# Two transformer layers: FFN, split-bf16 attention and a block-quantised FFN

A Trainium2 kernel in raw Bass, and a series of changes to it. Each change is traced through the code, then its result is given.

Each engine runs the same `program`, which steps through FFN, projection, attention and block-quantised FFN phases for two layers; semaphores carry every cross-engine dependency. In `ffn_phase` the INNER = 16 hidden columns are divided: ACT fills `h_sb` columns below HA, DVE fills HA to HP - 1 and folds the rest into `hsum`, and PE accumulates all of them into `bank[2 + par]` in two `pe_g` calls placed around `pe_s`. The q and k projections are split into three bf16 parts, saved to DRAM and reloaded by SP as stacked operands `qst` and `kst`, four slots deep. Attention runs a software pipeline of units: PE computes scores, DVE takes negated row maxima, PE transposes them in bank 3, ACT copies them out, and SP writes them back as three extra rows of `qst` so that `pe_shifted` yields shifted, masked scores. Semaphore counts are absolute over both layers, so most attention waits are formulas in `qd`, `slot` and `p`.

## The inputs

The reference program's inputs, by name, type and shape:

~~~text
L0_attn_x: float32 [8, 256, 128]
L0_attn_ocr_context: float32 [4, 256, 128]
L0_attn_Wq: float32 [128, 128]
L0_attn_bq: float32 [128]
L0_attn_Wk: float32 [128, 128]
L0_attn_bk: float32 [128]
L0_attn_Wv: float32 [128, 128]
L0_attn_bv: float32 [128]
L0_attn_Wo: float32 [128, 128]
L0_attn_bo: float32 [128]
L0_attn_ocr_bias: float32 [128]
L0_ffn_Win: float32 [128, 64]
L0_ffn_bin_: float32 [64]
L0_ffn_W1: float32 [64, 16]
L0_ffn_b1: float32 [64, 16]
L0_ffn_W2: float32 [64, 16]
L0_ffn_b2: float32 [64]
L0_ffn_Wout: float32 [64, 128]
L0_ffn_bout: float32 [128]
L1_attn_W_dq: float32 [64, 128]
L1_attn_W_uq: float32 [128, 64]
L1_attn_W_dkv: float32 [64, 128]
L1_attn_W_uk: float32 [128, 64]
L1_attn_W_uv: float32 [128, 64]
L1_attn_W_o: float32 [128, 128]
L1_ffn_w_gate: float32 [352, 128]
L1_ffn_w_up: float32 [352, 128]
L1_ffn_w_down: float32 [128, 352]
~~~

## The kernel

This version passes the check below. Parts that the changes do not touch are left out, as marked.

~~~python
import numpy as np
import concourse.bass as bass
from concourse import mybir
from contextlib import ExitStack
B, S, D = 8, 256, 128
P = 128
H, HD = 16, 8
NT = B * S // P
M, INNER = 64, 16
KVL, QL = 64, 64
FI = 352
BLK = 16
NPART = 3
NQK = NPART * NPART * HD
NST = NQK + NPART
EPS = 1e-5
BAND = 2
BAND_UNIT = 10.0
QSCALE = BAND_UNIT / HD ** 0.5
HH = H // 2
HA = 9
HP = 11
NEG = -1e30
ROUND = 1.5 * 2.0 ** 22
EXP_BITS = 0x7F800000
TIE_DOWN = 1.0 - 2.0 ** -22
PACKED = [("bin2", 1), ("w1", INNER), ("b1", INNER), ("w2", INNER), ("b2", 1), ("win", M), ("wout", D), ("bout", D),
          ("wqT", D), ("wkT", D), ("wvT", D), ("woT", D), ("bq", 1), ("ocr", 1), ("bk", 1), ("bv", D), ("bo", D),
          ("wuk", KVL), ("wuv", KVL), ("lwoT", D), ("wdn", FI)]
PACKED64 = [("wdq", D), ("wuqT", D), ("wdkv", D)]
PK_FFN = sum(w for _, w in PACKED[:8])
def build(nc, A, out_d):
    f32, bf16, i32 = mybir.dt.float32, mybir.dt.bfloat16, mybir.dt.int32
    ALU, ACT, AX = mybir.AluOpType, mybir.ActivationFunctionType, mybir.AxisListType
    ctx = ExitStack()
    sems = {}
    def sem(name):
        if name not in sems:
            sems[name] = ctx.enter_context(nc.semaphore(name))
        return sems[name]
    with ctx:
        def sb(name, shape, dt=f32):
            return ctx.enter_context(nc.sbuf_tensor(name, shape, dt))
        psum = ctx.enter_context(nc.psum_tensor("psum", [P, 8, 512], f32))
        bank = [psum[:, i] for i in range(8)]
        x = sb("x", [P, NT, D])
        ident = sb("ident", [P, P])
        identb = sb("identb", [P, P], bf16)
        bandm = sb("bandm", [P, P + BAND], bf16)
        bandm2 = sb("bandm2", [P, P + BAND], bf16)
        maskqk = sb("maskqk", [P, P], bf16)
        maskkq = sb("maskkq", [P, P], bf16)
# ... lines 53 to 58 left out
        def packed(tensor, layout, name):
            lo = sum(w for _, w in layout[:[k for k, _ in layout].index(name)])
            return tensor[:, lo:lo + dict(layout)[name]]
# ... lines 62 to 65 left out
        b2e = sb("b2e", [P, 1])
        dw2 = sb("dw2", [P, HP, P])
        hbout = sb("hbout", [P, D])
        wqT, wkT, wvT, woT, bq, ocr, bk, bv, bo = (packed(pk, PACKED, k) for k in ("wqT", "wkT", "wvT", "woT", "bq", "ocr", "bk", "bv", "bo"))
# ... lines 70 to 76 left out
        wk1 = sb("wk1", [D, D])
        wv1 = sb("wv1", [D, D])
        wgn = sb("wgn", [P, 3, D])
        wun = sb("wun", [P, 3, D])
        wgT = sb("wgT", [D, FI])
        wuT = sb("wuT", [D, FI])
        wdT = sb("wdT", [P, 3, D])
        def two(name, shape, dt=f32):
            return [sb(f"{name}{i}", shape, dt) for i in range(2)]
        stat = two("stat", [P, 4, 6])
        mv = two("mv", [P, 4, 2])
        carrier = sb("carrier", [P, 1])
        veps = two("veps", [P, 4])
        rstd = two("rstd", [P, 4])
        xn = two("xn", [P, 4, D])
        xT = two("xT", [D, 512])
        s_sb = two("s_sb", [P, 256])
        h_sb = two("h_sb", [P, INNER, 256])
        g_sb = two("g_sb", [P, 256])
        hv = two("hv", [P, 256])
        hsum = two("hsum", [P, 256])
        qk_f = [two("q_f", [D, 2, S]), two("k_f", [D, 2, S])]
        qk_r = [sb("q_r", [D, 2, S]), sb("k_r", [D, 2, S])]
        parts = [two("q_parts", [D, 2, NPART, S], bf16), two("k_parts", [D, 2, NPART, S], bf16)]
        q_dram = nc.dram_tensor("q_dram", (2, B, NPART, NPART, HD, H, S), bf16).ap()
        k_dram = nc.dram_tensor("k_dram", (2, B, NPART, HD, H, S), bf16).ap()
        v_all = sb("v_all", [P, NT, H, HD])
        v_b = two("v_b", [P, 2, H, 32])
        qst = [sb(f"qst{i}", [NST, HH, S], bf16) for i in range(4)]
        kst = [sb(f"kst{i}", [NST, HH, S], bf16) for i in range(4)]
        nm3 = two("nm3", [P, HH, 3])
        nm = two("nm", [P, HH, 2])
        nmr = sb("nmr", [P, HH * 2])
        nmb = sb("nmb", [P, NPART, HH * 2], bf16)
        nmp = two("nmp", [P, NPART, 32])
        nmT = two("nmT", [NPART * 32, P], bf16)
        pexp = [h_sb[0][:, 4 * i:4 * i + 4].rearrange("p (e a) c -> p e (a c)", e=2) for i in range(4)]
        ou = two("ou", [P, 2, 2, P])
        rsum = sb("rsum", [P, 2, HH, 1])
        o_sb = two("o_sb", [P, 2, H, HD])
        oT = sb("oT", [D, 2, P])
        def quant_buffers(tag, width):
            return {k: sb(f"{tag}_{k}", [P, width]) for k in "vptq"} | \
                   {k: sb(f"{tag}_{k}", [P, width // BLK]) for k in ("am", "sc0", "sc1", "rr", "rs")}
# ... lines 121 to 129 left out
        def wait(eng, name, value):
            if isinstance(value, int) and value <= 0:
                return
            eng.wait_ge(sem(name), value)
        def step(eng, which, ph, k):
            for name, v in ph["entry"].get((which, k), []):
                eng.wait_ge(sem(name), v)
            if which in ph:
                ph[which](eng, k + ph["first"], k % 2, lambda lag: 0 <= k - lag < ph["n"])
        def loop(eng, which, ph, lo, hi):
            if which in ph:
                with eng.Fori(lo // 2, hi // 2) as i:
                    ph[which](eng, 2 * i + ph["first"], 0, lambda lag: True)
                    ph[which](eng, 2 * i + (ph["first"] + 1), 1, lambda lag: True)
        def tiles(lo, n):
            return x[:, bass.ds(lo, n)]
# ... lines 146 to 166 left out
        def ln_pool(pool, nu, par, nt):
            pool.wait_ge(sem("ln_veps"), nu + 1)
            nc.gpsimd.tensor_tensor(rstd[par][:, 0:nt], veps[par][:, 0:nt], mhalf[:, 0:nt], ALU.pow).then_inc(sem("ln_rstd"), 1)
        def xT_pe(pe, nu, tu, par):
            pe.wait_ge(sem("ln_xn"), nu + 1)
            wait(pe, "xT_copied", tu)
            for t in range(4):
                last = nc.tensor.transpose(bank[0][:, t * P:(t + 1) * P], xn[par][:, t], ident[:])
            last.then_inc(sem("xT_ps"), 1)
        def xT_act(act, tu, par, reader, count):
            act.wait_ge(sem("xT_ps"), tu + 1)
            wait(act, reader, count)
            nc.scalar.activation(xT[par][:], bank[0], ACT.Copy).then_inc(sem("xT_copied"), 1)
        def bias_pool(pool, lo, nt, bias, ready, value, done):
            pool.wait_ge(sem(ready), value)
            nc.gpsimd.tensor_tensor(tiles(lo, nt), tiles(lo, nt), bias[:].unsqueeze(1).to_broadcast([P, nt, D]), ALU.add).then_inc(sem(done), 1)
        def ffn_phase(inst, nu0, tu0, x_ready, entry, quantise={}):
            f0 = 4 * inst
            def pe_s(pe, u, par):
                pe.wait_ge(sem("xT_copied"), u + (tu0 - f0) + 1)
                wait(pe, "f_s", u)
                nc.tensor.matmul(bank[1][0:M, 0:256], win[:], xT[par][:, 0:256], start=True, stop=True)
                nc.tensor.matmul(bank[1][M:P, 0:256], win[:], xT[par][:, 256:512], start=True, stop=True).then_inc(sem("f_sps"), 1)
            def pe_g(pe, u, par, js):
                if js[0] == 0:
                    wait(pe, "f_g", u - 1)
                for j in js:
                    if j < HA:
                        pe.wait_ge(sem("f_ha"), u * HA + (j + 1))
                    elif j < HP:
                        pe.wait_ge(sem("f_hd"), u * (HP - HA) + (j - HA + 1))
                    else:
                        pe.wait_ge(sem("f_sum"), (u + 1) * (INNER - HP))
                    last = nc.tensor.matmul(bank[2 + par][:, 0:256], dw2[:, j] if j < HP else ident[:],
                                            h_sb[par][:, j] if j < HP else hsum[par][:], start=(j == 0), stop=(j == HP))
                if js[-1] == HP:
                    last.then_inc(sem("f_gps"), 1)
            def pe_out(pe, u, par):
                pe.wait_ge(sem("f_g"), u + 1)
                wait(pe, "f_x", u - 1)
                for t in range(4):
                    r = slice(M * (t // 2), M * (t // 2) + M)
                    last = nc.tensor.matmul(bank[4 + 2 * par + t // 2][:, (t % 2) * P:(t % 2) * P + P], g_sb[par][r, (t % 2) * P:(t % 2) * P + P],
                                            wout[r, :], start=True, stop=True)
                last.then_inc(sem("f_ops"), 1)
            def pe_body(pe, k, par, there):
                if there(0):
                    xT_pe(pe, k + (nu0 - f0), k + (tu0 - f0), par)
                if there(2):
                    pe_out(pe, k - 2, par)
                if there(1):
                    pe_g(pe, k - 1, 1 - par, range(0, HP // 2))
                if there(0):
                    pe_s(pe, k, par)
                if there(1):
                    pe_g(pe, k - 1, 1 - par, range(HP // 2, HP + 1))
            def act_body(act, k, par, there):
                if there(0):
                    u = k
                    xT_act(act, u + (tu0 - f0), par, "f_sps", u - 1)
                    act.wait_ge(sem("f_sps"), u + 1)
                    wait(act, "f_gps", u - 1)
                    wait(act, "f_hv", (u - 1) * (INNER - HP))
                    nc.scalar.activation(s_sb[par][:], bank[1][:, 0:256], ACT.Identity, bias=bin2[:, 0:1]).then_inc(sem("f_s"), 1)
                    act.wait_ge(sem("f_s"), u + 1)
                    for j in range(HA):
                        nc.scalar.activation(h_sb[par][:, j], s_sb[par][:], ACT.Relu, bias=b1[:, j:j + 1], scale=w1[:, j:j + 1]).then_inc(sem("f_ha"), 1)
                if there(1):
                    u = k - 1
                    act.wait_ge(sem("f_gps"), u + 1)
                    wait(act, "f_ops", u - 1)
                    nc.scalar.activation(g_sb[1 - par][:], bank[3 - par][:, 0:256], ACT.Copy).then_inc(sem("f_g"), 1)
            def dve_hidden(dve, u, par):
                ns = INNER - HP
                dve.wait_ge(sem("f_s"), u + 1)
                wait(dve, "f_gps", u - 1)
                def hidden(out, j):
                    return nc.vector.tensor_scalar(out, s_sb[par][:], w1[:, j:j + 1], nb1[:, j:j + 1], ALU.mult, ALU.max)
                for i in range(ns):
                    j = HP + i
                    wait(dve, "f_sum", u * ns + (i - 1))
                    hidden(hv[i % 2][:], j).then_inc(sem("f_hv"), 1)
                    if i < HP - HA:
                        hidden(h_sb[par][:, HA + i], HA + i).then_inc(sem("f_hd"), 1)
                    if u in quantise:
                        for n in range(2 * i, min(2 * i + 2, STEPS)):
                            weight_step(dve, quantise[u], n)
                    dve.wait_ge(sem("f_hv"), u * ns + (i + 1))
                    if i == 0:
                        ins = nc.vector.tensor_scalar(hsum[par][:], hv[i % 2][:], w2[:, j:j + 1], b2e[:, 0:1], ALU.mult, ALU.add)
                    else:
                        dve.wait_ge(sem("f_sum"), u * ns + i)
                        ins = nc.vector.scalar_tensor_tensor(hsum[par][:], hv[i % 2][:], w2[:, j:j + 1], hsum[par][:], ALU.mult, ALU.add)
                    ins.then_inc(sem("f_sum"), 1)
            def dve_body(dve, k, par, there):
                if there(0):
# ... lines 263 to 282 left out
        NSAVE = 16 * 2 * (NPART + 1)
        def proj_phase(inst, nu0, tu0, x_ready, entry, prepare):
# ... lines 285 to 296 left out
            def saved(eng, u):
                wait(eng, f"p_dram{u % 2}", NSAVE * (u // 2 + 1))
# ... lines 299 to 312 left out
            def act_second(act, u, par, which, tag):
                act.wait_ge(sem(f"p_{tag}r"), u + 1)
                nc.scalar.activation(parts[which][par][:, :, 1], qk_r[which][:], ACT.Copy).then_inc(sem(f"p_{tag}2"), 1)
            def split_first(eng, ops, u, par, which, tag):
                eng.wait_ge(sem(f"p_{tag}f"), u + 1)
                wait(eng, f"p_{tag}parts", u)
                ops.tensor_tensor(qk_r[which][:], qk_f[which][par][:], parts[which][par][:, :, 0], ALU.subtract).then_inc(sem(f"p_{tag}r"), 1)
            def split_second(eng, ops, u, par, which, tag):
                eng.wait_ge(sem(f"p_{tag}2"), u + 1)
                ops.tensor_tensor(parts[which][par][:, :, 2], qk_r[which][:], parts[which][par][:, :, 1], ALU.subtract).then_inc(sem(f"p_{tag}parts"), 1)
            def sp_save(sp, u, par):
                sp.wait_ge(sem("p_qparts"), u + 1)
                sp.wait_ge(sem("p_kparts"), u + 1)
                for e in range(2):
                    el = bass.ds(2 * (u - p0) + e, 1)
                    for j in range(NPART):
                        sp.dma_start(q_dram[inst, el, :, j].rearrange("a i d h t -> (a d h) i t"), parts[0][par][:, e]).then_inc(sem(f"p_dram{par}"), 16)
                    sp.dma_start(k_dram[inst, el].rearrange("a j d h t -> (a d h) j t"), parts[1][par][:, e]).then_inc(sem(f"p_dram{par}"), 16)
# ... lines 331 to 347 left out
            def act_body(act, k, par, there):
                if there(1):
                    act_first(act, k - 1, 1 - par, 0, "q")
                    act_first(act, k - 1, 1 - par, 1, "k")
                if there(0):
                    xT_act(act, k + (tu0 - p0), par, "p_vps", k - 1)
                for n in prepare.get(k - p0, []):
                    act_prepared(act, n)
                if there(1):
                    act_second(act, k - 1, 1 - par, 0, "q")
                    act_second(act, k - 1, 1 - par, 1, "k")
# ... lines 359 to 368 left out
            def pool_body(pool, k, par, there):
                if there(2):
                    split_second(pool, nc.gpsimd, k - 2, par, 0, "q")
                if there(0):
                    ln_pool(pool, k + (nu0 - p0), par, 4)
                if there(1):
                    split_first(pool, nc.gpsimd, k - 1, 1 - par, 0, "q")
                if l0 and there(0):
                    bias_pool(pool, 4 * (k - p0), 4, bo, "ln_xn", k + (nu0 - p0) + 1, "p_xb")
            def sp_body(sp, k, par, there):
                if there(2):
                    sp_save(sp, k - 2, par)
            return dict(pe=pe_body, act=act_body, dve=dve_body, pool=pool_body, sp=sp_body, first=p0, n=4, entry=entry)
        PR = HH // 2
        NSTACK = 16 * (1 + NPART)
        NROW = 16 * NPART
        def attn_phase(inst):
            l0 = inst == 0
            q0 = 4 * inst
            b0 = 8 * inst
            def heads(slot):
                return HH * (slot % 2)
            def sp_stack(sp, qd, slot):
                bpar = slot // 2
                el = bass.ds(2 * (qd - q0) + bpar, 1)
                wait(sp, "a_pv", PR * 4 * qd + PR * (slot - 3))
                hs = slice(heads(slot), heads(slot) + HH)
                sp.dma_start(qst[slot][0:NQK], q_dram[inst, el, :, :, :, hs].rearrange("a i j d h t -> (a i j d) h t")).then_inc(sem(f"a_stack{slot}"), 16)
                for i in range(NPART):
                    r = slice(i * NPART * HD, (i + 1) * NPART * HD)
                    sp.dma_start(kst[slot][r], k_dram[inst, el, :, :, hs].rearrange("a j d h t -> (a j d) h t")).then_inc(sem(f"a_stack{slot}"), 16)
            def pool_vb(pool, qd, bpar):
                wait(pool, "a_pv", PR * 4 * qd + PR * (2 * bpar - 2))
                nc.gpsimd.tensor_copy(v_b[bpar][:, :, :, 0:HD], v_all[:, bass.ds(4 * (qd - q0) + 2 * bpar, 2)]).then_inc(sem("a_vb"), 1)
            def sp_rows(sp, qd, slot):
                sp.wait_ge(sem("a_nTc"), 4 * qd + (slot + 1))
                for i in range(NPART):
                    sp.dma_start(qst[slot][NQK + i:NQK + i + 1].rearrange("o h (t q) -> o h t q", q=P),
                                 nmT[slot % 2][32 * i:32 * i + 2 * HH, :]).then_inc(sem(f"a_row{slot}"), 16)
            def pe_scores(pe, qd, slot, p):
                if p == 0:
                    pe.wait_ge(sem(f"a_stack{slot}"), NSTACK * (qd + 1))
                for e in range(2):
                    h = 2 * p + e
                    wait(pe, "a_max", HH * 4 * qd + (HH * slot + h - 1))
                    ps = bank[e]
                    q, k = qst[slot][0:NQK, h], kst[slot][0:NQK, h]
                    if l0:
                        nc.tensor.matmul(ps[:, 0:S], q[:, 0:P], k[:, 0:S], start=True, stop=True)
                        last = nc.tensor.matmul(ps[:, S:2 * S], q[:, P:S], k[:, 0:S], start=True, stop=True)
                    else:
                        nc.tensor.matmul(ps[:, 0:P], q[:, 0:P], k[:, 0:P], start=True, stop=False)
                        nc.tensor.matmul(ps[:, 0:P], identb[:], maskqk[:], start=False, stop=True)
                        nc.tensor.matmul(ps[:, P:2 * P], q[:, P:S], k[:, 0:P], start=True, stop=True)
                        nc.tensor.matmul(ps[:, 2 * P:3 * P], q[:, P:S], k[:, P:S], start=True, stop=False)
                        last = nc.tensor.matmul(ps[:, 2 * P:3 * P], identb[:], maskqk[:], start=False, stop=True)
                    last.then_inc(sem("a_s"), 1)
            def pe_shifted(pe, qd, slot, p):
                if p == 0:
                    pe.wait_ge(sem(f"a_row{slot}"), NROW * (qd + 1))
                wait(pe, "a_exp", PR * 4 * qd + (PR * slot + p - 1))
                for e in range(2):
                    h = 2 * p + e
                    ps = bank[4 + 2 * (p % 2) + e]
                    q, k = qst[slot][:, h], kst[slot][:, h]
                    if l0:
                        nc.tensor.matmul(ps[:, 0:P + BAND], k[:, 0:P], q[:, 0:P + BAND], start=True, stop=False)
                        nc.tensor.matmul(ps[:, 0:P + BAND], identb[:], bandm[:], start=False, stop=True)
                        nc.tensor.matmul(ps[:, P + BAND:S], k[:, 0:P], q[:, P + BAND:S], start=True, stop=True)
                        nc.tensor.matmul(ps[:, S:S + P - BAND], k[:, P:S], q[:, 0:P - BAND], start=True, stop=True)
                        nc.tensor.matmul(ps[:, S + P - BAND:2 * S], k[:, P:S], q[:, P - BAND:S], start=True, stop=False)
                        last = nc.tensor.matmul(ps[:, S + P - BAND:2 * S], identb[:], bandm2[:], start=False, stop=True)
                    else:
                        nc.tensor.matmul(ps[:, 0:P], k[:, 0:P], q[:, 0:P], start=True, stop=False)
                        nc.tensor.matmul(ps[:, 0:P], identb[:], maskkq[:], start=False, stop=True)
                        nc.tensor.matmul(ps[:, P:S], k[:, 0:P], q[:, P:S], start=True, stop=True)
                        nc.tensor.matmul(ps[:, S:S + P], k[:, P:S], q[:, P:S], start=True, stop=False)
                        last = nc.tensor.matmul(ps[:, S:S + P], identb[:], maskkq[:], start=False, stop=True)
                last.then_inc(sem("a_t"), 1)
            def pe_values(pe, qd, slot, p):
                bpar = slot // 2
                if p == 0:
                    pe.wait_ge(sem("a_vb"), 2 * qd + (bpar + 1))
                    wait(pe, "a_ou", 4 * qd + slot)
                pe.wait_ge(sem("a_exp"), PR * 4 * qd + (PR * slot + p + 1))
                for e in range(2):
                    h = 2 * p + e
                    out = bank[2][32 * (h % 4):32 * (h % 4) + 32, (h // 4) * S:(h // 4 + 1) * S]
                    v = v_b[bpar][:, :, heads(slot) + h]
                    nc.tensor.matmul(out, v[:, 0], pexp[p][:, e, 0:S], start=True, stop=False)
                    if l0:
                        last = nc.tensor.matmul(out, v[:, 1], pexp[p][:, e, S:2 * S], start=False, stop=True)
                    else:
                        last = nc.tensor.matmul(out[:, P:S], v[:, 1], pexp[p][:, e, S:S + P], start=False, stop=True)
                last.then_inc(sem("a_pv"), 1)
            def pe_ouT(pe, qd, slot):
# ... lines 465 to 471 left out
                last.then_inc(sem("a_ouT"), 1)
            def pe_maxT(pe, qd, slot):
                pe.wait_ge(sem("a_nmp"), 4 * qd + (slot + 1))
                wait(pe, "a_nTc", 4 * qd + slot)
                wait(pe, "a_o", 4 * qd + (slot - 2))
                if l0 and slot % 2 == 0:
                    wait(pe, "a_y", 2 * qd + (slot // 2) - 1)
                nc.tensor.transpose(bank[3][0:NPART * 32, 0:P], nmp[slot % 2][:].rearrange("p i r -> p (i r)"), ident[:]).then_inc(sem("a_nT"), 1)
# ... lines 480 to 495 left out
            def act_maxT(act, qd, slot):
                act.wait_ge(sem("a_nT"), 4 * qd + (slot + 1))
                wait(act, f"a_row{(slot - 2) % 4}", NROW * (qd + (1 if slot >= 2 else 0)))
                nc.scalar.activation(nmT[slot % 2][:], bank[3][0:NPART * 32, 0:P], ACT.Copy).then_inc(sem("a_nTc"), 1)
            def act_ou(act, qd, slot):
                act.wait_ge(sem("a_pv"), PR * 4 * qd + PR * (slot + 1))
                wait(act, "a_ouT", 4 * qd + (slot - 1))
                nc.scalar.activation(ou[slot % 2][:].rearrange("p g t q -> p (g t q)"), bank[2], ACT.Copy).then_inc(sem("a_ou"), 1)
            def act_oT(act, qd, bpar):
                act.wait_ge(sem("a_oT"), 2 * qd + (bpar + 1))
                wait(act, "a_yps", 2 * qd + bpar)
                nc.scalar.activation(oT[:].rearrange("d t q -> d (t q)"), bank[3][:, 0:2 * P], ACT.Copy).then_inc(sem("a_oTc"), 1)
            def dve_max(dve, qd, slot, p):
                for e in range(2):
                    h = 2 * p + e
                    dve.wait_ge(sem("a_s"), HH * 4 * qd + (HH * slot + h + 1))
                    if l0:
                        nc.vector.tensor_reduce(nm[slot % 2][:, h], bank[e].rearrange("p (t k) -> p t k", t=2), AX.X, ALU.max,
                                                negate=True).then_inc(sem("a_max"), 1)
                    else:
                        nc.vector.tensor_reduce(nm3[slot % 2][:, h], bank[e][:, 0:3 * P].rearrange("p (t k) -> p t k", t=3), AX.X, ALU.max,
                                                negate=True).then_inc(sem("a_max"), 1)
            def dve_split(dve, qd, slot):
                u = 4 * qd + slot
                dve.wait_ge(sem("a_max"), HH * 4 * qd + HH * (slot + 1))
                if not l0:
                    nc.vector.tensor_copy(nm[slot % 2][:, :, 0], nm3[slot % 2][:, :, 0])
                    nc.vector.tensor_tensor(nm[slot % 2][:, :, 1], nm3[slot % 2][:, :, 1], nm3[slot % 2][:, :, 2], ALU.min).then_inc(sem("a_nm"), 1)
                    dve.wait_ge(sem("a_nm"), u - (4 * q0 - 1))
                m = nm[slot % 2][:].rearrange("p h t -> p (h t)")
                nc.vector.tensor_copy(nmb[:, 0], m).then_inc(sem("a_n1"), 1)
                dve.wait_ge(sem("a_n1"), u + 1)
                nc.vector.tensor_tensor(nmr[:], m, nmb[:, 0], ALU.subtract).then_inc(sem("a_n2"), 1)
                dve.wait_ge(sem("a_n2"), u + 1)
                nc.vector.tensor_copy(nmb[:, 1], nmr[:]).then_inc(sem("a_n3"), 1)
                dve.wait_ge(sem("a_n3"), u + 1)
                nc.vector.tensor_tensor(nmb[:, 2], nmr[:], nmb[:, 1], ALU.subtract).then_inc(sem("a_n4"), 1)
                dve.wait_ge(sem("a_n4"), u + 1)
                wait(dve, "a_nT", u - 1)
                nc.vector.tensor_copy(nmp[slot % 2][:, :, 0:2 * HH], nmb[:]).then_inc(sem("a_nmp"), 1)
            def dve_norm(dve, qd, slot):
                u = 4 * qd + slot
                dve.wait_ge(sem("a_ouT"), 4 * qd + (slot + 1))
                wait(dve, "a_o", u)
                ps = bank[3].rearrange("p (t h r) -> p t h r", t=2, h=HH)
                nc.vector.reciprocal(rsum[:], ps[:, :, :, HD:HD + 1]).then_inc(sem("a_rs"), 1)
                dve.wait_ge(sem("a_rs"), u + 1)
                if slot % 2 == 0:
                    if l0:
                        wait(dve, "a_oT", 2 * qd + slot // 2 - 1)
                    else:
                        wait(dve, "a_x", 2 * (qd - q0) + slot // 2 - 1)
                nc.vector.tensor_tensor(o_sb[slot // 2][:, :, heads(slot):heads(slot) + HH], ps[:, :, :, 0:HD],
                                        rsum[:].to_broadcast([P, 2, HH, HD]), ALU.mult).then_inc(sem("a_o"), 1)
            def dve_y(dve, qd, bpar):
                dve.wait_ge(sem("a_yps"), 2 * qd + (bpar + 1))
                xs = tiles(4 * (qd - q0) + 2 * bpar, 2)
                nc.vector.tensor_tensor(xs, bank[3][:, 0:2 * P].rearrange("p (t d) -> p t d", t=2), xs, ALU.add).then_inc(sem("a_y"), 1)
            def pool_x(pool, qd, bpar):
                pool.wait_ge(sem("a_o"), 4 * qd + (2 * bpar + 2))
                xs = tiles(4 * (qd - q0) + 2 * bpar, 2)
                nc.gpsimd.tensor_tensor(xs, xs, o_sb[bpar][:].rearrange("p t h d -> p t (h d)"), ALU.add).then_inc(sem("a_x"), 1)
            def neighbour(qd, slot, by):
                return (qd + (slot + by) // 4, (slot + by) % 4)
            def unit(eng, which, qd, slot, has_prev, has_1, has_2, has_3):
                prev, n1, n2, n3 = (neighbour(qd, slot, k) for k in (-1, 1, 2, 3))
                done = has_prev and slot % 2 == 0
                db = (prev[0], prev[1] // 2)
                if which == "sp":
                    if has_1:
                        sp_rows(eng, *n1)
                    if has_3:
                        sp_stack(eng, *n3)
                    return
                if which == "pool":
                    if slot % 2 == 0:
                        if has_2:
                            pool_vb(eng, n2[0], n2[1] // 2)
                        if done and not l0:
                            pool_x(eng, *db)
                    return
                for p in range(PR):
                    if which == "pe":
                        pe_shifted(eng, qd, slot, p)
                        if has_2:
# ... lines 581 to 583 left out
                        elif has_prev:
                            pe_values(eng, *prev, PR - 1)
                        if p == 0 and has_1:
                            pe_maxT(eng, *n1)
                        if p == 1 and has_prev:
                            if has_1:
                                eng.wait_ge(sem("a_nTc"), 4 * n1[0] + (n1[1] + 1))
                            pe_ouT(eng, *prev)
                        if p == 2 and done and l0:
                            pe_oT(eng, *db)
                        if p == 3 and done and l0:
                            pe_y(eng, *db)
                    if which == "act":
# ... lines 597 to 599 left out
                        if p == 0 and has_1:
                            act_maxT(eng, *n1)
                        if p == 2 and done and l0:
                            act_oT(eng, *db)
                    if which == "dve":
                        if has_2:
                            dve_max(eng, *n2, p)
                        if p == 1 and has_prev:
                            dve_norm(eng, *prev)
                if which == "dve":
                    if has_2:
                        dve_split(eng, *n2)
                    if done and l0:
                        dve_y(eng, *db)
            last = (q0 + 3, 3)
            def prefetch(eng, which):
                if which == "sp":
                    eng.wait_ge(sem("p_dram0"), NSAVE * (2 * inst + 1))
                    for slot in range(3):
                        sp_stack(eng, q0, slot)
            def front(eng, which):
                for name, v in {"pe": [("p_v", 4 * inst + 4), ("p_qf", 4 * inst + 4), ("p_kf", 4 * inst + 4)],
                                "pool": [("p_v", 4 * inst + 4)],
                                "sp": [("p_dram0", NSAVE * (2 * inst + 2)), ("p_dram1", NSAVE * (2 * inst + 2))]}.get(which, []):
                    eng.wait_ge(sem(name), v)
                for slot in range(2):
                    if which == "pe":
                        for p in range(PR):
                            pe_scores(eng, q0, slot, p)
                    if which == "dve":
                        for p in range(PR):
                            dve_max(eng, q0, slot, p)
                        dve_split(eng, q0, slot)
                if which == "sp":
                    sp_rows(eng, q0, 0)
                if which == "pe":
                    pe_maxT(eng, q0, 0)
                if which == "act":
                    act_maxT(eng, q0, 0)
                if which == "pool":
                    pool_vb(eng, q0, 0)
            def quad(eng, which, n, beside):
                if n == 0:
                    for slot in range(4):
                        unit(eng, which, q0, slot, slot > 0, True, True, True)
                elif n == 1:
                    with eng.Fori(q0 + 1, q0 + 3) as i:
                        for slot in range(4):
                            unit(eng, which, i, slot, True, True, True, True)
                else:
                    for slot in range(4):
                        beside(slot)
                        unit(eng, which, q0 + 3, slot, True, slot < 3, slot < 2, slot < 1)
            def back(eng, which):
                if which == "pe":
# ... lines 655 to 660 left out
                if l0:
                    if which == "pe":
                        pe_oT(eng, q0 + 3, 1)
                        pe_y(eng, q0 + 3, 1)
                    if which == "act":
                        act_oT(eng, q0 + 3, 1)
# ... lines 667 to 671 left out
        STEPS = 8
        def quant_step(dve, n, src, width, bf, tag, count, par):
            nb = width // BLK
            def blocks(t):
                return t.rearrange("p (b k) -> p b k", k=BLK)
# ... lines 677 to 699 left out
        def quant_v_pool(pool, src, width, bf, tag, count):
            nb = width // BLK
            pool.wait_ge(sem(f"{tag}3"), count)
            nc.gpsimd.tensor_tensor(bf["v"][:, 0:width].rearrange("p (b k) -> p b k", k=BLK), src.rearrange("p (b k) -> p b k", k=BLK),
                                    bf["rs"][:, 0:nb].unsqueeze(2).to_broadcast([P, nb, BLK]), ALU.mult).then_inc(sem(f"{tag}4"), 1)
# ... lines 705 to 714 left out
        KB = (P, P, FI - 2 * P)
# ... lines 716 to 802 left out
            def act_body(act, k, par, there):
                if there(2):
                    act_f(act, k - 2, par)
                if there(4):
                    act_o(act, k - 4, par)
            return dict(pe=pe_body, act=act_body, dve=dve_body, pool=pool_body, first=d0, n=8, entry=entry)
        NW = 3
        def by_width(t):
            return t[:].rearrange("j (h d) -> j d h", d=HD)
# ... lines 812 to 817 left out
        def pe_prepare(pe, n):
            if n >= len(products):
                return pe_transpose(pe, n)
            dst, lhsT, rhs, needs = products[n]
            wait(pe, "c_pc", max(needs, n - 1))
            nc.tensor.matmul(bank[6 + n % 2][0:dst.shape[0], 0:D], lhsT, rhs, start=True, stop=True).then_inc(sem("c_pe"), 1)
        def act_prepared(act, n):
# ... lines 825 to 835 left out
        def weight_pool(pool, c):
            src, width = weights[c]
            quant_v_pool(pool, src, width, hbuf, "hq", c + 1)
            quant_pool(pool, src, width, hbuf, "hq", c + 1, (c + 1) % 2, [])
# ... lines 840 to 858 left out
        def constants(eng, which, stage):
            g = nc.gpsimd
            if which != "pool":
                return
            if stage == 0:
                g.memset(mask_f[:], 0.0).then_inc(sem("c_m"), 1)
                g.memset(band_f[:], 1.0).then_inc(sem("c_b"), 1)
# ... lines 866 to 870 left out
                                pattern=[[-1, P]], channel_multiplier=1).then_inc(sem("c_m"), 1)
                eng.wait_ge(sem("c_b"), 1)
                g.affine_select(out=band_f[:], in_=band_f[:], compare_op=ALU.is_ge, fill=0.0, base=0,
                                pattern=[[1, P + 2 * BAND]], channel_multiplier=-1).then_inc(sem("c_b"), 1)
                eng.wait_ge(sem("c_b"), 2)
                g.affine_select(out=band_f[:], in_=band_f[:], compare_op=ALU.is_ge, fill=0.0, base=2 * BAND,
                                pattern=[[-1, P + 2 * BAND]], channel_multiplier=1).then_inc(sem("c_b"), 1)
            if stage == 1:
                for i in range(2):
                    g.memset(v_b[i][:, :, :, HD:HD + 1], 1.0)
                    g.memset(v_b[i][:, :, :, HD + 1:], 0.0)
                    g.memset(nmp[i][:], 0.0)
            if stage >= 1:
                for i in (2 * stage - 2, 2 * stage - 1):
                    last = g.memset(kst[i][:], 1.0)
                last.then_inc(sem("c_const"), 1)
        def biases(eng, which):
            if which != "sp":
                eng.wait_ge(sem("in_w"), NLOAD)
            if which == "dve":
                eng.wait_ge(sem("c_b"), 3)
                eng.wait_ge(sem("c_m"), 3)
                nc.vector.tensor_copy(identb[:], ident[:])
                nc.vector.tensor_copy(maskqk[:], mask_f[:])
                nc.vector.tensor_copy(maskkq[:], mask_f2[:])
                nc.vector.tensor_copy(bandm[:], band_f[:, BAND:P + 2 * BAND])
                nc.vector.tensor_copy(bandm2[:], band_f[:, 0:P + BAND]).then_inc(sem("c_masks"), 1)
                nc.vector.tensor_tensor(bqs[:], bq[:], ocr[:], ALU.add).then_inc(sem("c_q"), 1)
                eng.wait_ge(sem("c_q"), 1)
                nc.vector.tensor_scalar(bqs[:], bqs[:], QSCALE, None, ALU.mult).then_inc(sem("c_q"), 1)
            if which == "act":
                eng.wait_ge(sem("c_q"), 2)
            if which == "pe":
                eng.wait_ge(sem("c_masks"), 1)
# ... lines 905 to 910 left out
        ffn_b = ffn_phase(1, 8, 8, lambda t: ("a_y", 2 * (t + 1)),
                          {("pe", 0): [("a_max", HH * 16)],
                           ("pe", 1): [("a_y", 8), ("c_pc", len(products) + 3), ("a_exp", PR * 16)]})
        fp4_a = fp4_phase(0, 12, lambda t: ("f_x", 5) if isinstance(t, int) and t < 2 else ("f_x", 8),
                          {("pe", 2): [("f_x", 8)]})
        proj_b = proj_phase(1, 20, 12, lambda t: ("d_x", 1 + 2 * (t + 1)),
# ... lines 917 to 921 left out
        def program(eng, which):
            def run(ph, lo, hi):
                for k in range(lo, hi):
                    step(eng, which, ph, k)
            def both(ph, lo, hi, then):
                for k in range(lo, hi):
                    step(eng, which, ph, k)
                    step(eng, which, then, k - lo)
            def next_ffn(slot):
                if slot == 3 and which in ("dve", "pool"):
                    step(eng, which, ffn_b, 0)
            def next_fp4(slot):
                if slot >= 2:
                    step(eng, which, fp4_b, slot - 2)
            def attention(at, beside):
                at["front"](eng, which)
                for n in (0, 1, 3):
                    at["quad"](eng, which, n, beside)
                at["back"](eng, which)
            for k in range(4):
                step(eng, which, ffn_a, k)
                if k:
                    constants(eng, which, k - 1)
            if which == "sp":
                eng.wait_ge(sem("c_const"), 2)
            biases(eng, which)
            both(ffn_a, 4, 6, proj_a)
            run(proj_a, 2, 4)
            attn_a["prefetch"](eng, which)
            run(proj_a, 4, 6)
            attention(attn_a, next_ffn)
            if which in ("pe", "act"):
                step(eng, which, ffn_b, 0)
            run(ffn_b, 1, 3)
            both(ffn_b, 3, 6, fp4_a)
            run(fp4_a, 3, 4)
            loop(eng, which, fp4_a, 4, 8)
            run(fp4_a, 8, 9)
            both(fp4_a, 9, 12, proj_b)
            run(proj_b, 3, 4)
            attn_b["prefetch"](eng, which)
            run(proj_b, 4, 6)
            attention(attn_b, next_fp4)
            run(fp4_b, 2, 4)
            loop(eng, which, fp4_b, 4, 8)
            run(fp4_b, 8, 12)
# ... lines 968 to 985 left out
            sp.wait_ge(sem("out"), 4 * 16)
        NLOAD = 16 * (2 + 4)
        @block.gpsimd
        def _(pool):
            g = nc.gpsimd
            g.memset(ident[:], 0.0).then_inc(sem("c_z"), 1)
            pool.wait_ge(sem("c_z"), 1)
            g.affine_select(out=ident[:], in_=ident[:], compare_op=ALU.not_equal, fill=1.0, base=0,
                            pattern=[[-1, P]], channel_multiplier=1).then_inc(sem("c_id"), 1)
            g.memset(mhalf[:], -0.5).then_inc(sem("c_z"), 1)
            g.memset(wgn[:, 2], 0.0).then_inc(sem("c_wz"), 1)
            g.memset(wun[:, 2], 0.0).then_inc(sem("c_wz"), 1)
            pool.wait_ge(sem("c_z"), 2)
            pool.wait_ge(sem("c_hb"), 1)
            program(pool, "pool")
        @block.vector
        def _(dve):
            v = nc.vector
            dve.wait_ge(sem("c_id"), 1)
            dve.wait_ge(sem("in_f"), 16)
            v.tensor_scalar(nb1[:], b1[:], -1.0, None, ALU.mult).then_inc(sem("d_x"), 1)
            v.tensor_scalar(hbout[:], bout[:], 0.5, None, ALU.mult).then_inc(sem("c_hb"), 1)
            for j in range(HP):
                last = v.tensor_scalar(dw2[:, j], ident[:], w2[:, j:j + 1], None, ALU.mult)
            v.tensor_tensor(w2b1[:], w2[:], b1[:], ALU.mult).then_inc(sem("c_v"), 1)
            dve.wait_ge(sem("c_v"), 1)
            v.tensor_reduce(b2s[:], w2b1[:, HA:INNER], AX.X, ALU.add).then_inc(sem("c_v"), 1)
            dve.wait_ge(sem("c_v"), 2)
            v.tensor_tensor(b2e[:], b2[:], b2s[:], ALU.add).then_inc(sem("c_small"), 1)
            program(dve, "dve")
        @block.scalar
        def _(act):
            act.wait_ge(sem("c_small"), 1)
            program(act, "act")
# ... lines 1020 to 1026 left out
    def two(a):
        return np.concatenate([a, a], axis=0)
    def by_width(a):
        return np.swapaxes(a.reshape(a.shape[:-1] + (H, HD)), -1, -2).reshape(a.shape)
    def rows(a):
        return np.broadcast_to(a[None, :], (P, a.shape[0]))
# ... lines 1033 to 1042 left out
def kernel(**inputs):
# ... lines 1044 to 1049 left out
    A = {k: nc.dram_tensor(f"in_{k}", a.shape, mybir.dt.from_np(a.dtype), kind="ExternalInput").ap() for k, a in host.items()}
    out_d = nc.dram_tensor("out_x", (B, S, D), mybir.dt.float32, kind="ExternalOutput").ap()
# ... lines 1052 to 1054 left out
~~~

## The check

Each version is built for the chip and then run in the instruction-level simulator with its race detector on. The run must end, and the outputs must be finite and agree with the reference within bounds. A version can fail by a data race (a PSUM bank conflict among them), a semaphore race, a deadlock, NaN or inf, wrong values, a read of memory that it has not written, or a refusal by the build. The simulator fills memory that was never written with NaN and refuses most reads of bytes that still belong to an earlier tile.

## Change 1, to the kernel above

~~~diff
--- before.py
+++ after.py
@@ -19,7 +19,7 @@
 QSCALE = BAND_UNIT / HD ** 0.5
 HH = H // 2
 HA = 9
-HP = 11
+HP = 13
 NEG = -1e30
 ROUND = 1.5 * 2.0 ** 22
 EXP_BITS = 0x7F800000
@@ -180,6 +180,7 @@
         def bias_pool(pool, lo, nt, bias, ready, value, done):
             pool.wait_ge(sem(ready), value)
             nc.gpsimd.tensor_tensor(tiles(lo, nt), tiles(lo, nt), bias[:].unsqueeze(1).to_broadcast([P, nt, D]), ALU.add).then_inc(sem(done), 1)
+        SPLIT_AT = 1
         def ffn_phase(inst, nu0, tu0, x_ready, entry, quantise={}):
             f0 = 4 * inst
             def pe_s(pe, u, par):
@@ -215,11 +216,11 @@
                 if there(2):
                     pe_out(pe, k - 2, par)
                 if there(1):
-                    pe_g(pe, k - 1, 1 - par, range(0, HP // 2))
+                    pe_g(pe, k - 1, 1 - par, range(0, SPLIT_AT))
                 if there(0):
                     pe_s(pe, k, par)
                 if there(1):
-                    pe_g(pe, k - 1, 1 - par, range(HP // 2, HP + 1))
+                    pe_g(pe, k - 1, 1 - par, range(SPLIT_AT, HP + 1))
             def act_body(act, k, par, there):
                 if there(0):
                     u = k
@@ -244,7 +245,7 @@
                     return nc.vector.tensor_scalar(out, s_sb[par][:], w1[:, j:j + 1], nb1[:, j:j + 1], ALU.mult, ALU.max)
                 for i in range(ns):
                     j = HP + i
-                    wait(dve, "f_sum", u * ns + (i - 1))
+                    wait(dve, "f_sum", u * ns + max(i - 1, 0))
                     hidden(hv[i % 2][:], j).then_inc(sem("f_hv"), 1)
                     if i < HP - HA:
                         hidden(h_sb[par][:, HA + i], HA + i).then_inc(sem("f_hd"), 1)
@@ -562,10 +563,10 @@
                 done = has_prev and slot % 2 == 0
                 db = (prev[0], prev[1] // 2)
                 if which == "sp":
+                    if has_3:
+                        sp_stack(eng, *n3)
                     if has_1:
                         sp_rows(eng, *n1)
-                    if has_3:
-                        sp_stack(eng, *n3)
                     return
                 if which == "pool":
                     if slot % 2 == 0:
@@ -626,14 +627,14 @@
                     if which == "pe":
                         for p in range(PR):
                             pe_scores(eng, q0, slot, p)
+                            if slot == 1 and p == 1:
+                                pe_maxT(eng, q0, 0)
                     if which == "dve":
                         for p in range(PR):
                             dve_max(eng, q0, slot, p)
                         dve_split(eng, q0, slot)
                 if which == "sp":
                     sp_rows(eng, q0, 0)
-                if which == "pe":
-                    pe_maxT(eng, q0, 0)
                 if which == "act":
                     act_maxT(eng, q0, 0)
                 if which == "pool":
@@ -880,10 +881,8 @@
                     g.memset(v_b[i][:, :, :, HD:HD + 1], 1.0)
                     g.memset(v_b[i][:, :, :, HD + 1:], 0.0)
                     g.memset(nmp[i][:], 0.0)
-            if stage >= 1:
-                for i in (2 * stage - 2, 2 * stage - 1):
-                    last = g.memset(kst[i][:], 1.0)
-                last.then_inc(sem("c_const"), 1)
+            if stage == 2:
+                g.memset(kst[3][:], 1.0).then_inc(sem("c_const"), 1)
         def biases(eng, which):
             if which != "sp":
                 eng.wait_ge(sem("in_w"), NLOAD)
@@ -995,6 +994,9 @@
             g.memset(mhalf[:], -0.5).then_inc(sem("c_z"), 1)
             g.memset(wgn[:, 2], 0.0).then_inc(sem("c_wz"), 1)
             g.memset(wun[:, 2], 0.0).then_inc(sem("c_wz"), 1)
+            for i in range(3):
+                last = g.memset(kst[i][:], 1.0)
+            last.then_inc(sem("c_const"), 1)
             pool.wait_ge(sem("c_z"), 2)
             pool.wait_ge(sem("c_hb"), 1)
             program(pool, "pool")
~~~

The change sets HP to 13, splits pe_g at SPLIT_AT, adjusts the f_sum wait, swaps sp_stack and sp_rows, moves the first pe_maxT, and fills kst[0..2] earlier. Two things are to be checked: whether sp_stack ahead of sp_rows leaves every a_pv and a_nTc wait satisfiable, and whether dve_hidden fills every h_sb column from HA to HP - 1 and raises f_hd to the counts pe_g awaits.

Write U for 4 * qd + slot. In unit U, `sp_stack` for U + 3 waits for `a_pv` at 4U, whose last increment is PE's `pe_values(eng, *prev, PR - 1)` in its unit U. The `pe_shifted` ahead of it needs `a_row` of U, which SP issued one unit earlier or in `front`. `sp_rows` for U + 1 needs `a_nTc` at U + 2, from `pe_maxT` and `act_maxT`, neither of which waits for that stack. Both waits can be met.

With HA = 9 and HP = 13, `ns` is INNER - HP = 3 while HP - HA is 4. The branch `if i < HP - HA:` runs for i = 0, 1, 2, filling columns 9, 10 and 11 and raising `f_hd` by 3 a unit. ACT fills 0 to 8, so nothing in `ffn_phase` writes column 12.

For u = 0, j = 12, `pe_g` awaits `f_hd` at 4. Unit 1's first pass supplies it, since `pe_s` for unit 1 precedes `range(SPLIT_AT, HP + 1)`. PE then reads `h_sb[0][:, 12]`, which is unwritten. Units in `quantise` also lose steps 6 and 7, but that fourth increment precedes any `weight_step` of unit 1.

Verdict: it reads memory that it has not written, or goes out of bounds.

Result: the version read memory that it had not written, or went out of bounds.

~~~text
RuntimeError: Attempt to read data for sbuf tensor h_sb0 (id: 52) accessed memory that's uninitialized
~~~

## Change 2, to the kernel above

~~~diff
--- before.py
+++ after.py
@@ -880,10 +880,8 @@
                     g.memset(v_b[i][:, :, :, HD:HD + 1], 1.0)
                     g.memset(v_b[i][:, :, :, HD + 1:], 0.0)
                     g.memset(nmp[i][:], 0.0)
-            if stage >= 1:
-                for i in (2 * stage - 2, 2 * stage - 1):
-                    last = g.memset(kst[i][:], 1.0)
-                last.then_inc(sem("c_const"), 1)
+            if stage == 2:
+                g.memset(kst[3][:], 1.0).then_inc(sem("c_const"), 1)
         def biases(eng, which):
             if which != "sp":
                 eng.wait_ge(sem("in_w"), NLOAD)
@@ -995,6 +993,9 @@
             g.memset(mhalf[:], -0.5).then_inc(sem("c_z"), 1)
             g.memset(wgn[:, 2], 0.0).then_inc(sem("c_wz"), 1)
             g.memset(wun[:, 2], 0.0).then_inc(sem("c_wz"), 1)
+            for i in range(3):
+                last = g.memset(kst[i][:], 1.0)
+            last.then_inc(sem("c_const"), 1)
             pool.wait_ge(sem("c_z"), 2)
             pool.wait_ge(sem("c_hb"), 1)
             program(pool, "pool")
~~~

The change moves the memsets of kst[0], kst[1] and kst[2] into the gpsimd block ahead of program, leaving only that of kst[3] in constants at stage 2. Two things are to be checked: whether c_const reaching 2 means all four kst buffers are filled before sp_stack writes them, and whether the v_b and nmp memsets of stage 1 remain ordered before later users of those buffers.

The gpsimd block now issues memsets of `kst[0]`, `kst[1]` and `kst[2]`, and only the last adds 1 to `c_const`. Stage 2 of `constants`, reached at k = 3 of the first loop in `program`, fills `kst[3]` and adds the other 1. The Trainium skill's TensorE page calls GPSIMD strict FIFO per Q7 core, so when a memset has completed on all cores, the earlier ones have too. SP runs `eng.wait_ge(sem("c_const"), 2)` before `prefetch`, so all four buffers hold 1.0 before `sp_stack` writes rows 0 to 71 and leaves rows 72 to 74 as ones.

The `v_b` and `nmp` memsets stay in stage 1, ahead of the `kst[3]` memset on the same queue, so `c_const` at 2 covers them as well. DVE first writes `nmp` in `dve_split`, behind `a_max`, which follows `a_s`, which follows `a_stack`, which SP raises only after its `c_const` wait. PE reads `v_b` behind `a_vb`, raised by `pool_vb` later on Pool itself. Both buffers remain ordered.

Verdict: it passes the check.

Result: the version passed the check.

## Change 3, on top of change 2

~~~diff
--- before.py
+++ after.py
@@ -18,8 +18,8 @@
 BAND_UNIT = 10.0
 QSCALE = BAND_UNIT / HD ** 0.5
 HH = H // 2
-HA = 9
-HP = 11
+HA = 8
+HP = 10
 NEG = -1e30
 ROUND = 1.5 * 2.0 ** 22
 EXP_BITS = 0x7F800000
@@ -180,6 +180,7 @@
         def bias_pool(pool, lo, nt, bias, ready, value, done):
             pool.wait_ge(sem(ready), value)
             nc.gpsimd.tensor_tensor(tiles(lo, nt), tiles(lo, nt), bias[:].unsqueeze(1).to_broadcast([P, nt, D]), ALU.add).then_inc(sem(done), 1)
+        SPLIT_AT = 3
         def ffn_phase(inst, nu0, tu0, x_ready, entry, quantise={}):
             f0 = 4 * inst
             def pe_s(pe, u, par):
@@ -219,7 +220,7 @@
                 if there(0):
                     pe_s(pe, k, par)
                 if there(1):
-                    pe_g(pe, k - 1, 1 - par, range(HP // 2, HP + 1))
+                    pe_g(pe, k - 1, 1 - par, range(SPLIT_AT, HP + 1))
             def act_body(act, k, par, there):
                 if there(0):
                     u = k
@@ -244,7 +245,7 @@
                     return nc.vector.tensor_scalar(out, s_sb[par][:], w1[:, j:j + 1], nb1[:, j:j + 1], ALU.mult, ALU.max)
                 for i in range(ns):
                     j = HP + i
-                    wait(dve, "f_sum", u * ns + (i - 1))
+                    wait(dve, "f_sum", u * ns + max(i - 1, 0))
                     hidden(hv[i % 2][:], j).then_inc(sem("f_hv"), 1)
                     if i < HP - HA:
                         hidden(h_sb[par][:, HA + i], HA + i).then_inc(sem("f_hd"), 1)
@@ -626,14 +627,14 @@
                     if which == "pe":
                         for p in range(PR):
                             pe_scores(eng, q0, slot, p)
+                            if slot == 1 and p == 1:
+                                pe_maxT(eng, q0, 0)
                     if which == "dve":
                         for p in range(PR):
                             dve_max(eng, q0, slot, p)
                         dve_split(eng, q0, slot)
                 if which == "sp":
                     sp_rows(eng, q0, 0)
-                if which == "pe":
-                    pe_maxT(eng, q0, 0)
                 if which == "act":
                     act_maxT(eng, q0, 0)
                 if which == "pool":
~~~

The change lowers HA to 8 and HP to 10, starts the second pe_g call at SPLIT_AT = 3, clamps the f_sum wait, and moves front's pe_maxT between slot 1's scores. Two things are to be checked: whether the a_nmp wait of the moved pe_maxT can be met at that point, and whether the two pe_g ranges accumulate each j from 0 to HP exactly once.

The moved `pe_maxT(eng, q0, 0)` waits for `a_nmp` at 4 * q0 + 1, raised at the end of `dve_split(eng, q0, 0)`. DVE issues that split before any `dve_max` of slot 1, and it needs only the eight slot 0 maxima and DVE's own `a_n1` to `a_n4`, with `a_nm` in layer 1; its `a_nT` wait is u - 1, which lies before this transpose. PE has issued all slot 0 scores by then, so the wait can be met.

HP is 10. The first `pe_g` call still takes `range(0, HP // 2)`, that is j = 0 to 4. The second takes `range(SPLIT_AT, HP + 1)` with SPLIT_AT = 3, that is j = 3 to 10. Both write `bank[2 + par][:, 0:256]`, and `start=(j == 0)` starts the group once, so every later matmul adds.

Columns j = 3 and j = 4 therefore enter twice: 13 matmuls run for 11 terms. Their `f_ha` waits already hold, so nothing stalls and `f_gps` rises normally. ACT copies the inflated sum to `g_sb`, `pe_out` multiplies it by `wout`, and the FFN output is wrong.

Verdict: it gives wrong values.

Result: the version gave wrong values.

~~~text
output 0 (8, 256, 128): relative error 4.881e-01 (under 2e-2 is asked for); farthest at (1, 214, 19): -15.556471824645996 for 5.310892105102539
~~~

## Change 4, on top of change 2

~~~diff
--- before.py
+++ after.py
@@ -18,8 +18,8 @@
 BAND_UNIT = 10.0
 QSCALE = BAND_UNIT / HD ** 0.5
 HH = H // 2
-HA = 9
-HP = 11
+HA = 10
+HP = 12
 NEG = -1e30
 ROUND = 1.5 * 2.0 ** 22
 EXP_BITS = 0x7F800000
@@ -180,6 +180,7 @@
         def bias_pool(pool, lo, nt, bias, ready, value, done):
             pool.wait_ge(sem(ready), value)
             nc.gpsimd.tensor_tensor(tiles(lo, nt), tiles(lo, nt), bias[:].unsqueeze(1).to_broadcast([P, nt, D]), ALU.add).then_inc(sem(done), 1)
+        SPLIT_AT = 1
         def ffn_phase(inst, nu0, tu0, x_ready, entry, quantise={}):
             f0 = 4 * inst
             def pe_s(pe, u, par):
@@ -215,7 +216,7 @@
                 if there(2):
                     pe_out(pe, k - 2, par)
                 if there(1):
-                    pe_g(pe, k - 1, 1 - par, range(0, HP // 2))
+                    pe_g(pe, k - 1, 1 - par, range(0, SPLIT_AT))
                 if there(0):
                     pe_s(pe, k, par)
                 if there(1):
@@ -244,7 +245,7 @@
                     return nc.vector.tensor_scalar(out, s_sb[par][:], w1[:, j:j + 1], nb1[:, j:j + 1], ALU.mult, ALU.max)
                 for i in range(ns):
                     j = HP + i
-                    wait(dve, "f_sum", u * ns + (i - 1))
+                    wait(dve, "f_sum", u * ns + max(i - 1, 0))
                     hidden(hv[i % 2][:], j).then_inc(sem("f_hv"), 1)
                     if i < HP - HA:
                         hidden(h_sb[par][:, HA + i], HA + i).then_inc(sem("f_hd"), 1)
@@ -562,10 +563,10 @@
                 done = has_prev and slot % 2 == 0
                 db = (prev[0], prev[1] // 2)
                 if which == "sp":
+                    if has_3:
+                        sp_stack(eng, *n3)
                     if has_1:
                         sp_rows(eng, *n1)
-                    if has_3:
-                        sp_stack(eng, *n3)
                     return
                 if which == "pool":
                     if slot % 2 == 0:
@@ -626,14 +627,14 @@
                     if which == "pe":
                         for p in range(PR):
                             pe_scores(eng, q0, slot, p)
+                            if slot == 1 and p == 1:
+                                pe_maxT(eng, q0, 0)
                     if which == "dve":
                         for p in range(PR):
                             dve_max(eng, q0, slot, p)
                         dve_split(eng, q0, slot)
                 if which == "sp":
                     sp_rows(eng, q0, 0)
-                if which == "pe":
-                    pe_maxT(eng, q0, 0)
                 if which == "act":
                     act_maxT(eng, q0, 0)
                 if which == "pool":
~~~

The change raises HA to 10 and HP to 12, ends the first pe_g call at SPLIT_AT = 1, clamps the f_sum wait, swaps sp_stack with sp_rows, and moves front's pe_maxT. Two things are to be checked: whether the two pe_g ranges together cover each j from 0 to HP exactly once, and whether sp_stack's a_pv wait can be met before sp_rows is issued.

HP is 12, so a full sum needs j = 0 to 12: twelve columns with `dw2[:, j]` and then `hsum` through `ident`. The first `pe_g` call takes `range(0, SPLIT_AT)` with SPLIT_AT = 1, which is j = 0 alone. The second call keeps `range(HP // 2, HP + 1)`, which is j = 6 to 12. Columns 1 to 5 belong to neither range.

ACT still writes those columns, since HA = 10, and raises `f_ha` for each, but PE never multiplies them. The waits for j = 6 onwards are counts that include the skipped columns, so they pass. `start=(j == 0)` and `stop=(j == HP)` both occur and `f_gps` rises once. `bank[2 + par]` thus holds 8 of 13 terms, and ACT copies this short sum to `g_sb` for `pe_out`.

For unit U = 4 * qd + slot, the `sp_stack` of U + 3 waits for `a_pv` at 4U, from PE's `pe_values` of the previous unit. PE needs for that the rows of U, issued by SP one unit before, so this order holds. The FFN output is wrong without any stall.

Verdict: it gives wrong values.

Result: the version gave wrong values.

~~~text
output 0 (8, 256, 128): relative error 5.592e-01 (under 2e-2 is asked for); farthest at (1, 229, 113): 3.1416165828704834 for -19.3225040435791
~~~

## Change 5, on top of change 2

~~~diff
--- before.py
+++ after.py
@@ -180,6 +180,7 @@
         def bias_pool(pool, lo, nt, bias, ready, value, done):
             pool.wait_ge(sem(ready), value)
             nc.gpsimd.tensor_tensor(tiles(lo, nt), tiles(lo, nt), bias[:].unsqueeze(1).to_broadcast([P, nt, D]), ALU.add).then_inc(sem(done), 1)
+        SPLIT_AT = 3
         def ffn_phase(inst, nu0, tu0, x_ready, entry, quantise={}):
             f0 = 4 * inst
             def pe_s(pe, u, par):
@@ -215,11 +216,11 @@
                 if there(2):
                     pe_out(pe, k - 2, par)
                 if there(1):
-                    pe_g(pe, k - 1, 1 - par, range(0, HP // 2))
+                    pe_g(pe, k - 1, 1 - par, range(0, SPLIT_AT))
                 if there(0):
                     pe_s(pe, k, par)
                 if there(1):
-                    pe_g(pe, k - 1, 1 - par, range(HP // 2, HP + 1))
+                    pe_g(pe, k - 1, 1 - par, range(SPLIT_AT, HP + 1))
             def act_body(act, k, par, there):
                 if there(0):
                     u = k
@@ -244,7 +245,7 @@
                     return nc.vector.tensor_scalar(out, s_sb[par][:], w1[:, j:j + 1], nb1[:, j:j + 1], ALU.mult, ALU.max)
                 for i in range(ns):
                     j = HP + i
-                    wait(dve, "f_sum", u * ns + (i - 1))
+                    wait(dve, "f_sum", u * ns + max(i - 1, 0))
                     hidden(hv[i % 2][:], j).then_inc(sem("f_hv"), 1)
                     if i < HP - HA:
                         hidden(h_sb[par][:, HA + i], HA + i).then_inc(sem("f_hd"), 1)
@@ -562,10 +563,10 @@
                 done = has_prev and slot % 2 == 0
                 db = (prev[0], prev[1] // 2)
                 if which == "sp":
+                    if has_3:
+                        sp_stack(eng, *n3)
                     if has_1:
                         sp_rows(eng, *n1)
-                    if has_3:
-                        sp_stack(eng, *n3)
                     return
                 if which == "pool":
                     if slot % 2 == 0:
@@ -626,6 +627,8 @@
                     if which == "pe":
                         for p in range(PR):
                             pe_scores(eng, q0, slot, p)
+                            if slot == 1 and p == 1:
+                                pe_maxT(eng, q0, 0)
                     if which == "dve":
                         for p in range(PR):
                             dve_max(eng, q0, slot, p)
~~~

The change splits both pe_g calls at SPLIT_AT = 3, clamps the f_sum wait, issues sp_stack before sp_rows, and adds a pe_maxT call among slot 1's scores in front. Two things are to be checked: whether a_nT rises exactly once per slot, so that act_maxT's and dve_split's counts match their transposes, and whether sp_stack's a_pv wait can be met before sp_rows is issued.

In `front`, PE now calls `pe_maxT(eng, q0, 0)` after slot 1's scores with p = 1, while the old call after the slot loop stays. Each call transposes into `bank[3][0:NPART * 32, 0:P]` and adds 1 to `a_nT`, so slot 0 raises it twice.

With q0 = 0, the first call lifts `a_nT` to 1, which releases `act_maxT(eng, q0, 0)`: ACT reads bank 3 into `nmT[0]`. PE goes on with scores p = 2 and 3, which wait on DVE's `a_max`, and reaches the second call. There `a_nmp` at 1 is already met, and `wait(pe, "a_nTc", 4 * qd + slot)` has value 0 and returns at once. Nothing holds this PE write behind ACT's read of the same bank and partitions 0 to 95. The Trainium skill's PSUM page calls such a pair a bank collision, which the hardware does not arbitrate. The extra count would also release `act_maxT` for slot 1 early, but that comes after this pair.

`sp_stack`'s `a_pv` wait asks only for units before the current one, whose rows SP has already issued, so that place holds.

Verdict: it fails with a data race.

Result: the version failed with a data race.

~~~text
PsumBankConflict: PSUM bank conflict (core 0): PE WRITE(psum) and the earlier Activation READ(psum) both use PSUM bank 3, partitions 0-31, and nothing orders them: the earlier instruction is Activation instruction #87 and engine PE is only synchronized with Activation instructions through #86. Two engines may not access one 2048-byte PSUM bank within the same 32-partition quadrant at the same time, reads included and whether or not their bytes overlap (here partitions 0-95 on Activation and 0-95 on PE): the bank is one single-ported RAM per partition and the hardware does not arbitrate. On trn2 the NEFF runs to completion and NRT reports TRAINIUM_NC_ERROR_TYPE_PSUM_COLLISION (NRT_EXEC_COMPLETED_WITH_ERR, code 1004), a colliding read can return corrupted data and a colliding Activation or DVE write is mostly dropped; measured for every pairing of a PE write, an Activation read or write and a DVE read or write in one block, clean across quadrants and across banks. Order the two with a semaphore wait, or put them on different banks. (neuron-cc's scheduler fences such pairs, in a pass concourse does not run; Tile serializes the accesses to each PSUM bank.)
[cut]
~~~

## Change 6, to the kernel above

~~~diff
--- before.py
+++ after.py
@@ -18,7 +18,7 @@
 BAND_UNIT = 10.0
 QSCALE = BAND_UNIT / HD ** 0.5
 HH = H // 2
-HA = 9
+HA = 8
 HP = 11
 NEG = -1e30
 ROUND = 1.5 * 2.0 ** 22
@@ -180,6 +180,7 @@
         def bias_pool(pool, lo, nt, bias, ready, value, done):
             pool.wait_ge(sem(ready), value)
             nc.gpsimd.tensor_tensor(tiles(lo, nt), tiles(lo, nt), bias[:].unsqueeze(1).to_broadcast([P, nt, D]), ALU.add).then_inc(sem(done), 1)
+        SPLIT_AT = 1
         def ffn_phase(inst, nu0, tu0, x_ready, entry, quantise={}):
             f0 = 4 * inst
             def pe_s(pe, u, par):
@@ -215,11 +216,11 @@
                 if there(2):
                     pe_out(pe, k - 2, par)
                 if there(1):
-                    pe_g(pe, k - 1, 1 - par, range(0, HP // 2))
+                    pe_g(pe, k - 1, 1 - par, range(0, SPLIT_AT))
                 if there(0):
                     pe_s(pe, k, par)
                 if there(1):
-                    pe_g(pe, k - 1, 1 - par, range(HP // 2, HP + 1))
+                    pe_g(pe, k - 1, 1 - par, range(SPLIT_AT, HP + 1))
             def act_body(act, k, par, there):
                 if there(0):
                     u = k
@@ -244,7 +245,7 @@
                     return nc.vector.tensor_scalar(out, s_sb[par][:], w1[:, j:j + 1], nb1[:, j:j + 1], ALU.mult, ALU.max)
                 for i in range(ns):
                     j = HP + i
-                    wait(dve, "f_sum", u * ns + (i - 1))
+                    wait(dve, "f_sum", u * ns + max(i - 1, 0))
                     hidden(hv[i % 2][:], j).then_inc(sem("f_hv"), 1)
                     if i < HP - HA:
                         hidden(h_sb[par][:, HA + i], HA + i).then_inc(sem("f_hd"), 1)
@@ -562,10 +563,10 @@
                 done = has_prev and slot % 2 == 0
                 db = (prev[0], prev[1] // 2)
                 if which == "sp":
+                    if has_3:
+                        sp_stack(eng, *n3)
                     if has_1:
                         sp_rows(eng, *n1)
-                    if has_3:
-                        sp_stack(eng, *n3)
                     return
                 if which == "pool":
                     if slot % 2 == 0:
@@ -626,14 +627,14 @@
                     if which == "pe":
                         for p in range(PR):
                             pe_scores(eng, q0, slot, p)
+                            if slot == 1 and p == 1:
+                                pe_maxT(eng, q0, 0)
                     if which == "dve":
                         for p in range(PR):
                             dve_max(eng, q0, slot, p)
                         dve_split(eng, q0, slot)
                 if which == "sp":
                     sp_rows(eng, q0, 0)
-                if which == "pe":
-                    pe_maxT(eng, q0, 0)
                 if which == "act":
                     act_maxT(eng, q0, 0)
                 if which == "pool":
~~~

The change lowers HA to 8, splits both pe_g calls at SPLIT_AT = 1, clamps the f_sum wait, swaps sp_stack and sp_rows, and moves front's pe_maxT among slot 1's scores. Two things are to be checked: whether dve_hidden's passes fill every h_sb column from HA to HP - 1 with matching f_hd counts, and whether sp_stack's a_pv wait can be met before sp_rows is issued.

With HA = 8 and HP = 11, `ns` is 5 and HP - HA is 3. The branch `if i < HP - HA:` runs for i = 0, 1, 2, filling `h_sb` columns 8, 9 and 10 and adding 3 to `f_hd` a unit; `pe_g` awaits u * 3 + 1, + 2 and + 3 for them. ACT fills columns 0 to 7 and adds 8 to `f_ha`, matching u * HA + (j + 1). `b2s` sums `w2b1[:, HA:INNER]`, so the bias follows HA. The `pe_g` ranges are j = 0 and j = 1 to 11, each term once, with `start` at 0 and `stop` at HP. The clamped wait asks for u * 5 at i = 0, counts that DVE's earlier unit raises.

For unit U = 4 * qd + slot, `sp_stack` of U + 3 waits for `a_pv` at 4U, ending with PE's `pe_values(eng, *prev, PR - 1)`. Ahead of that, `pe_shifted` needs the rows of U, issued by SP in unit U - 1 or `front`. The rows of U + 1 are first needed by the next unit's `pe_shifted`, so issuing them second closes no circle.

The moved `pe_maxT` awaits `a_nmp` from slot 0's `dve_split`, which DVE issues before slot 1's maxima.

Verdict: it passes the check.

Result: the version passed the check.
